# A change to a kernel

A Trainium2 kernel in Tile for eight cores. Each change is traced through the code before it is run; then its result is given, and at the end why.

## The inputs

From the reference program:

~~~python
kernel_name = 'mk_recurrent_d1_jaxref_r4_5c5fb3'
~~~

The reference program's inputs, by name, type and shape, before any split over the cores:

~~~text
L0_attn_x: bfloat16 [32, 512, 256]
L0_attn_x_proj_w: bfloat16 [64, 256]
L0_attn_dt_proj_w: bfloat16 [256, 32]
L0_attn_dt_proj_b: bfloat16 [256]
L0_attn_A_log: bfloat16 [256, 16]
L0_attn_D: bfloat16 [256]
L0_attn_x_proj_b_w: bfloat16 [64, 256]
L0_attn_dt_proj_b_w: bfloat16 [256, 32]
L0_attn_dt_proj_b_b: bfloat16 [256]
L0_attn_A_b_log: bfloat16 [256, 16]
L0_attn_D_b: bfloat16 [256]
L0_ffn_Wp1: bfloat16 [256, 128]
L0_ffn_bp1: bfloat16 [128]
L0_ffn_Wp2: bfloat16 [128, 8]
L0_ffn_bp2: bfloat16 [8]
L0_ffn_W1: bfloat16 [8, 256, 512]
L0_ffn_b1: bfloat16 [8, 512]
L0_ffn_W2: bfloat16 [8, 512, 256]
L0_ffn_b2: bfloat16 [8, 256]
L0_ffn_Wo: bfloat16 [256, 256]
L0_ffn_bo: bfloat16 [256]
~~~

## The kernel

This version passes the check below.

~~~python
import concourse.bass as bass
import concourse.tile as tile
from concourse import mybir
from concourse.kernels.custom_comms.mesh import tile_mesh_allgather_device
F32 = mybir.dt.float32
BF = mybir.dt.bfloat16
ACTF = mybir.ActivationFunctionType
ALU = mybir.AluOpType
ET = mybir.EngineType
NB, L, DI, NS, R = 4, 512, 256, 16, 32
P = "L0_attn_"
Q = "L0_ffn_"
LA = 12
CBN = 4
def input_shard_spec():
    return {"L0_attn_x": (("core_a", "core_b", "hbm"), None, None)}
def is_b(b, k, s):
    if b == 0 and k == 0 and s < 8:
        return False
    if b == 3 and k == 1 and s >= NS - 3:
        return False
    return s % 2 == 1
def kernel(tc, ins, outs):
    nc = tc.nc
    x_in, out = ins[P + "x"], outs[0]
    V, S, G, T, SY = nc.vector, nc.scalar, nc.gpsimd, nc.tensor, nc.sync
    from contextlib import ExitStack
    with ExitStack() as st:
        cst = st.enter_context(tc.sbuf_pool(name="cst", bufs=1))
        wk = st.enter_context(tc.sbuf_pool(name="wk", bufs=2))
        hp = st.enter_context(tc.sbuf_pool(name="hp", bufs=5))
        dgp = st.enter_context(tc.sbuf_pool(name="dgp", bufs=4))
        drp = st.enter_context(tc.tile_pool(name="drp", bufs=1, space=bass.MemoryType.DRAM))
        bxp = st.enter_context(tc.psum_pool(name="bxp", bufs=2))
        yp = st.enter_context(tc.psum_pool(name="yp", bufs=1))
        mp = st.enter_context(tc.psum_pool(name="mp", bufs=2))
        st.enter_context(tc.manual_schedule(engines={ET.PE, ET.Activation, ET.DVE, ET.Pool}))
        def ps(shape, dt=F32):
            return mp.tile(shape, dt, name="m", tag="m")
        xs = [cst.tile([128, 4, DI], BF, name="x%d" % b) for b in range(NB)]
        def ldx(b):
            SY.dma_start(out=xs[b][:], in_=x_in[b, :, :].rearrange("(j p) d -> p j d", p=128))
        xl = cst.tile([4, DI], BF, name="xl")
        pw = cst.tile([64, 2, DI], BF, name="pw")
        dtw = cst.tile([128, 2, 2, R], BF, name="dtw")
        al = cst.tile([128, 2, 2, NS], BF, name="al")
        dsm = cst.tile([128, 2, 2, 2], BF, name="dsm")
        wp1 = cst.tile([128, 2, 128], BF, name="wp1")
        wp2 = cst.tile([128, 8], BF, name="wp2")
        bp1 = cst.tile([128, 1], BF, name="bp1")
        bp2 = cst.tile([1, 8], BF, name="bp2")
        wo = cst.tile([128, 2, DI], BF, name="wo")
        bo = cst.tile([1, DI], BF, name="bo")
        ldx(0)
        S.dma_start(out=xl[:], in_=x_in[:, L - 1, :])
        names = (("dt_proj_w", "A_log", "D", "dt_proj_b"), ("dt_proj_b_w", "A_b_log", "D_b", "dt_proj_b_b"))
        S.dma_start(out=pw[:, 0, :], in_=ins[P + "x_proj_w"][:, :])
        SY.dma_start(out=dtw[:, :, 0, :], in_=ins[P + names[0][0]][:, :].rearrange("(h p) r -> p h r", p=128))
        S.dma_start(out=pw[:, 1, :], in_=ins[P + "x_proj_b_w"][:, :])
        SY.dma_start(out=dtw[:, :, 1, :], in_=ins[P + names[1][0]][:, :].rearrange("(h p) r -> p h r", p=128))
        S.dma_start(out=wp1[:], in_=ins[Q + "Wp1"][:, :].rearrange("(h p) d -> p h d", p=128))
        for k, (a, b_, c, d_) in enumerate(names):
            SY.dma_start(out=dsm[:, 1, k, :], in_=ins[P + d_][:].rearrange("(h p) -> p h", p=128))
        SY.dma_start(out=bp1[:], in_=ins[Q + "bp1"][:].unsqueeze(1))
        for k, (a, b_, c, d_) in enumerate(names):
            SY.dma_start(out=al[:, :, k, :], in_=ins[P + b_][:, :].rearrange("(h p) r -> p h r", p=128))
        SY.dma_start(out=wp2[:], in_=ins[Q + "Wp2"][:, :])
        SY.dma_start(out=bp2[:], in_=ins[Q + "bp2"][:].unsqueeze(0))
        for k, (a, b_, c, d_) in enumerate(names):
            SY.dma_start(out=dsm[:, 0, k, :], in_=ins[P + c][:].rearrange("(h p) -> p h", p=128))
        for b in range(1, NB):
            ldx(b)
        SY.dma_start(out=wo[:], in_=ins[Q + "Wo"][:, :].rearrange("(h p) d -> p h d", p=128))
        SY.dma_start(out=bo[:], in_=ins[Q + "bo"][:].unsqueeze(0))
        ones = cst.tile([128, 128], BF, name="ones")
        ident = cst.tile([128, 128], BF, name="ident")
        identf = cst.tile([128, 128], F32, name="identf")
        mhalf = cst.tile([128, 4], F32, name="mhalf")
        mvx = cst.tile([128, NB + 1, 4, 2], F32, name="mvx")
        rsx = cst.tile([128, NB + 1, 4], F32, name="rsx")
        pre = cst.tile([128, 1], F32, name="pre")
        V.memset(ones[:], 1.0)
        V.memset(mhalf[:], -0.5)
        V.memset(mvx[:], 1.0)
        S.activation(pre[:], mhalf[:, 0:1], ACTF.Gelu)
        G.affine_select(out=ident[:], in_=ones[:], pattern=[[1, 128]], compare_op=ALU.is_equal, fill=0.0, base=0, channel_multiplier=-1)
        G.tensor_copy(identf[:], ident[:])
        at = [cst.tile([128, 1025], BF, name="a%d" % i) for i in range(LA)]
        for t in at:
            G.memset(t[:, 0:1025:512], 0.0)
        def stats(b, js):
            bs = [wk.tile([128, 6], F32, name="bs", bufs=6) for _ in js]
            for q, j in zip(bs, js):
                V.bn_stats(q[:], xs[b][:, j, :])
            for q, j in zip(bs, js):
                V.bn_aggr(mvx[:, b, j, :], q[:])
        def rstd(b, n=4):
            v = wk.tile([128, 4], F32, name="ve")
            V.tensor_scalar(v[:, 0:n], mvx[:, b, 0:n, 1], 1e-5, None, ALU.add)
            G.tensor_tensor(rsx[:, b, 0:n], v[:, 0:n], mhalf[:, 0:n], ALU.pow)
        xn = {}
        def norm(b, j):
            if j == 0:
                xn[b] = wk.tile([128, 4, DI], BF, name="xn", tag="t2", bufs=3)
            V.tensor_scalar(xn[b][:, j, :], xs[b][:, j, :], mvx[:, b, j, 0:1], rsx[:, b, j:j + 1], ALU.subtract, ALU.mult)
        xnT = [cst.tile([128, 2, 512], BF, name="xnT%d" % b) for b in range(NB)]
        def tpose_pe(b):
            m = ps([128, 2, 4, 128], BF)
            for j in range(4):
                for h in range(2):
                    T.transpose(m[:, h, j, :], xn[b][:, j, h * 128:h * 128 + 128], ident[:])
            return m[:].rearrange("p h j t -> p h (j t)")
        Wd = [[cst.tile([128, 2, DI], BF, name="Wd%d%d" % (k, q)) for q in range(2)] for k in range(2)]
        pbT = cst.tile([128, 2, 64], BF, name="pbT")
        BC = [cst.tile([128, 4, 64], BF, name="BC%d" % b) for b in range(NB)]
        de = [[cst.tile([128, 2, 512], F32, name="de%d%d" % (b, k)) for k in range(2)] for b in range(NB)]
        uT = [[cst.tile([128, 4, DI], BF, name="uT%d%d" % (b, k)) for k in range(2)] for b in range(NB)]
        CTd = [drp.tile([32, 512], BF, name="CTd%d" % b) for b in range(NB)]
        dsf = cst.tile([128, 2, 2, 2], F32, name="dsf")
        gt = [cst.tile([128, 4, DI], BF, name="gt%d" % b) for b in range(NB)]
        def bc_pe(b):
            m = ps([128, 4, 64])
            for j in range(4):
                for h in range(2):
                    T.matmul(m[:, j, :], xnT[b][:, h, j * 128:j * 128 + 128], pbT[:, h, :], start=(h == 0), stop=(h == 1))
            return m
        def sp_pe(b, k, h):
            m = ps([128, 512])
            for q in range(2):
                for hi in range(2):
                    T.matmul(m[:], Wd[k][q][:, hi, h * 128:h * 128 + 128], xnT[b][:, hi, :], start=(q == 0 and hi == 0), stop=(q == 1 and hi == 1))
            return m
        def sp_act(m, b, k, h):
            S.activation(de[b][k][:, h, :], m[:], ACTF.Softplus, bias=dsf[:, 1, k, h:h + 1])
        def utr_pe(u):
            m = ps([128, 2, 4, 128], BF)
            for h in range(2):
                for j in range(4):
                    T.transpose(m[:, h, j, :], u[:, h, j * 128:j * 128 + 128], ident[:])
            return m
        def ut_out(b, k):
            return uT[b][k][:].rearrange("p j (h d) -> p h j d", h=2)
        def ct_pe(b):
            m = ps([32, 512])
            for h in range(2):
                T.matmul(m[:], pbT[:, h, 32:64], xnT[b][:, h, :], start=(h == 0), stop=(h == 1))
            return m
        def ct_act(m, b):
            ct = wk.tile([32, 512], BF, name="ct")
            S.activation(ct[:], m[:], ACTF.Copy)
            SY.dma_start(out=CTd[b][:], in_=ct[:])
        LR = NB
        bsl = wk.tile([128, 6], F32, name="bs", bufs=6)
        V.bn_stats(bsl[:4], xl[:])
        V.bn_aggr(mvx[:4, LR, 0, :], bsl[:4])
        rstd(LR, 1)
        stats(0, range(4))
        rstd(0)
        xln = cst.tile([4, DI], F32, name="xln")
        V.tensor_scalar(xln[:], xl[:], mvx[:4, LR, 0, 0:1], rsx[:4, LR, 0:1], ALU.subtract, ALU.mult)
        for q in range(10):
            m = ps([128, 128])
            for j in range(4):
                T.matmul(m[:], ones[:], ones[:], start=(j == 0), stop=(j == 3))
        m = ps([128, 2, 2, 32], BF)
        for h in range(2):
            for k in range(2):
                T.transpose(m[:, h, k, :], pw[32:64, k, h * 128:h * 128 + 128], ident[32:64, 32:64], tile_position=(32, 0))
        S.activation(pbT[:].rearrange("p h (q k s) -> p h k q s", q=2, k=2)[:, 0], m[:, 0].rearrange("p k (q s) -> p k q s", q=2), ACTF.Copy)
        S.activation(pbT[:].rearrange("p h (q k s) -> p h k q s", q=2, k=2)[:, 1], m[:, 1].rearrange("p k (q s) -> p k q s", q=2), ACTF.Copy)
        m = ps([32, 2, 2, 128], BF)
        for k in range(2):
            for h in range(2):
                T.transpose(m[:, k, h, :], dtw[:, h, k, :], ident[:])
        dtwT = cst.tile([32, 2, DI], BF, name="dtwT")
        S.activation(dtwT[:].rearrange("p k (h d) -> p k h d", h=2), m[:], ACTF.Copy)
        mw = []
        for k in range(2):
            m = ps([128, 2, DI])
            for hi in range(2):
                T.matmul(m[:, hi, :], pw[0:32, k, hi * 128:hi * 128 + 128], dtwT[:, k, :], start=True, stop=True)
            S.activation(Wd[k][0][:], m[:], ACTF.Copy)
            mw.append(m)
        G.tensor_copy(dsf[:, 1], dsm[:, 1])
        wp1f = cst.tile([128, 2, 128], F32, name="wp1f")
        G.tensor_copy(wp1f[:], wp1[:])
        bp1f = cst.tile([128, 1], F32, name="bp1f")
        G.tensor_copy(bp1f[:], bp1[:])
        V.tensor_tensor(Wd[0][1][:], mw[0][:], Wd[0][0][:], ALU.subtract)
        for j in range(4):
            norm(0, j)
        mt = tpose_pe(0)
        S.activation(xnT[0][:, 0, :], mt[:, 0, :], ACTF.Copy)
        V.tensor_copy(xnT[0][:, 1, :], mt[:, 1, :])
        V.tensor_tensor(Wd[1][1][:], mw[1][:], Wd[1][0][:], ALU.subtract)
        m = ps([128, 2, 4])
        for h in range(2):
            T.transpose(m[:, h, :], xln[:, h * 128:h * 128 + 128], identf[:4, :4])
        xlT = cst.tile([128, 2, 4], F32, name="xlT")
        V.tensor_copy(xlT[:], m[:])
        m = ps([128, 4])
        for h in range(2):
            T.matmul(m[:], wp1f[:, h, :], xlT[:, h, :], start=(h == 0), stop=(h == 1))
        gl = cst.tile([128, 4], F32, name="gl")
        S.activation(gl[:], m[:], ACTF.Gelu, bias=bp1f[:, 0:1])
        u = wk.tile([128, 2, 512], BF, name="u", tag="t2", bufs=3)
        sp_act(sp_pe(0, 0, 0), 0, 0, 0)
        V.tensor_tensor(u[:, 0], de[0][0][:, 0, :], xnT[0][:, 0, :], ALU.mult)
        sp_act(sp_pe(0, 0, 1), 0, 0, 1)
        V.tensor_tensor(u[:, 1], de[0][0][:, 1, :], xnT[0][:, 1, :], ALU.mult)
        mb = bc_pe(0)
        V.tensor_copy(BC[0][:], mb[:])
        mu = utr_pe(u)
        for h in range(2):
            V.tensor_copy(ut_out(0, 0)[:, h], mu[:, h])
        sp_act(sp_pe(0, 1, 0), 0, 1, 0)
        sp_act(sp_pe(0, 1, 1), 0, 1, 1)
        aneg = cst.tile([128, 2, 2, NS], F32, name="aneg")
        S.activation(aneg[:], al[:], ACTF.Exp)
        V.tensor_scalar(aneg[:], aneg[:], -1.0, None, ALU.mult)
        rt = {"W": {}}
        def consts():
            wp2f = cst.tile([128, 8], F32, name="wp2f")
            V.tensor_copy(wp2f[:], wp2[:])
            bp2f = cst.tile([1, 8], F32, name="bp2f")
            V.tensor_copy(bp2f[:], bp2[:])
            m = ps([1, 4, 8])
            for b in range(NB):
                T.matmul(m[:, b, :], gl[:, b:b + 1], wp2f[:], start=True, stop=True)
            V.tensor_copy(dsf[:, 0], dsm[:, 0])
            dsum = cst.tile([128, 2], F32, name="dsum")
            V.tensor_tensor(dsum[:], dsf[:, 0, 0, :], dsf[:, 0, 1, :], ALU.add)
            diagd = cst.tile([128, 2, 128], BF, name="diagd")
            for h in range(2):
                V.tensor_scalar(diagd[:, h, :], ident[:], dsum[:, h:h + 1], None, ALU.mult)
            rt["diagd"] = diagd
            yield
            lg = cst.tile([1, 4, 8], F32, name="lg")
            V.tensor_tensor(lg[:], m[:], bp2f[:].unsqueeze(1).to_broadcast([1, 4, 8]), ALU.add)
            mx = cst.tile([1, 4, 8], F32, name="mx")
            ix = cst.tile([1, 4, 8], mybir.dt.uint32, name="ix")
            for b in range(NB):
                V.max_with_indices(mx[:, b, :], ix[:, b, :], lg[:, b, :])
            rt["ix"] = ix
            bos = cst.tile([1, DI], BF, name="bos")
            V.tensor_scalar(bos[:], bo[:], 0.3, None, ALU.mult)
            rt["bos"] = bos
            yield
        def wload(b):
            e = nc.sync.value_load(rt["ix"][0:1, b, 0:1], min_val=0, max_val=7)
            w1 = wk.tile([128, 2, 512], BF, name="w1", bufs=3)
            w2 = wk.tile([128, 4, DI], BF, name="w2", bufs=3)
            b1 = cst.tile([128, 4], BF, name="b1_%d" % b)
            b2 = cst.tile([128, 2], BF, name="b2_%d" % b)
            SY.dma_start(out=w1[:], in_=ins[Q + "W1"][bass.ds(e, 1), :, :].rearrange("e (h p) f -> p (e h) f", p=128))
            SY.dma_start(out=w2[:], in_=ins[Q + "W2"][bass.ds(e, 1), :, :].rearrange("e (h p) f -> p (e h) f", p=128))
            SY.dma_start(out=b1[:], in_=ins[Q + "b1"][bass.ds(e, 1), :].rearrange("e (h p) -> p (e h)", p=128))
            SY.dma_start(out=b2[:], in_=ins[Q + "b2"][bass.ds(e, 1), :].rearrange("e (h p) -> p (e h)", p=128))
            b1f = cst.tile([128, 4], F32, name="b1f_%d" % b)
            b2f = cst.tile([128, 2], F32, name="b2f_%d" % b)
            rt["W"][b] = (w1, w2, b1f, b2f, b1, b2)
        hold = [False]
        state_done = set()
        def pipe(items):
            prev = None
            for pe, post in items:
                if prev:
                    prev[1](prev[0])
                prev = (pe(), post)
                yield
            prev[1](prev[0])
        def ut_items(b, k):
            u = wk.tile([128, 2, 512], BF, name="u", tag="t2", bufs=3)
            G.tensor_tensor(u[:], de[b][k][:], xnT[b][:], ALU.mult)
            return (lambda: utr_pe(u), lambda m: S.activation(ut_out(b, k), m[:], ACTF.Copy))
        def late_u(b, k):
            it = ut_items(b, k)
            yield
            yield
            yield from pipe([it])
        def background():
            yield from consts()
            u01 = ut_items(0, 1)
            for b in range(3):
                wload(b)
            yield from pipe([(lambda: ct_pe(0), lambda m: ct_act(m, 0))])
            yield
            yield from pipe([u01])
            for b in range(1, NB):
                stats(b, (0, 1))
                yield
                stats(b, (2, 3))
                yield
                rstd(b)
                yield
                if b > 1:
                    yield from tpc(b - 1)
                norm(b, 0)
                norm(b, 1)
                yield
                norm(b, 2)
                norm(b, 3)
                yield
            yield from tpc(NB - 1)
            hold[0] = True
            its = []
            for b in range(1, NB):
                for k in range(2):
                    for h in range(2):
                        its.append((lambda b=b, k=k, h=h: sp_pe(b, k, h), lambda m, b=b, k=k, h=h: sp_act(m, b, k, h)))
            yield from pipe(its)
            hold[0] = False
            state_done.add("de")
            yield
            yield from late_u(1, 0)
            for b in range(NB):
                yield from ffn(b)
                if b < NB - 1:
                    yield from late_u(b + 1, 1)
                if b < NB - 2:
                    yield from late_u(b + 2, 0)
        def tpc(b):
            def post(m):
                S.activation(xnT[b][:], m, ACTF.Copy)
            def bcpost(m):
                S.activation(BC[b][:], m[:], ACTF.Copy)
            yield from pipe([(lambda: tpose_pe(b), post)])
            yield from pipe([(lambda: bc_pe(b), bcpost), (lambda: ct_pe(b), lambda m: ct_act(m, b))])
        def ffn(b):
            if b == 1:
                wload(3)
            w1, w2, b1f, b2f, b1, b2 = rt["W"][b]
            G.tensor_copy(b1f[:], b1[:])
            G.tensor_scalar(b2f[:], b2[:], 0.3, 1.0, ALU.mult, ALU.mult)
            yield
            h1 = wk.tile([128, 4, 512], BF, name="h1", bufs=1)
            rr = wk.tile([128, 2, 512], BF, name="rr")
            def up(f):
                m = ps([128, 512])
                for h in range(2):
                    T.matmul(m[:], w1[:, h, f * 128:f * 128 + 128], xnT[b][:, h, :], start=(h == 0), stop=(h == 1))
                return m
            def down(q):
                m = ps([128, 512])
                for f in range(4):
                    T.matmul(m[:], w2[:, f, q * 128:q * 128 + 128], h1[:, f, :], start=(f == 0), stop=(f == 3))
                return m
            def gate_pe(i):
                m = ps([128, 2, DI])
                for jj in range(2):
                    j = i * 2 + jj
                    for q in range(2):
                        T.matmul(m[:, jj, :], rr[:, q, j * 128:j * 128 + 128], wo[:, q, :], start=(jj == 0 and q == 0), stop=False)
                    T.matmul(m[:, jj, :], ones[0:1, :], rt["bos"][:], start=False, stop=False)
                    for h in range(2):
                        T.matmul(m[:, jj, h * 128:h * 128 + 128], xnT[b][:, h, j * 128:j * 128 + 128], ident[:], start=False, stop=(jj == 1 and h == 1))
                return m
            tz = {}
            def gate_act(m, i):
                mm = m[:].rearrange("p a d -> p (a d)")
                th = wk.tile([128, 512], BF, name="th", tag="t1", bufs=6)
                zb = wk.tile([128, 512], BF, name="zb", tag="t1", bufs=6)
                S.activation(th[:], mm, ACTF.Tanh, scale=0.5)
                S.activation(zb[:], mm, ACTF.Copy)
                tz[i] = (th, zb)
            def gate_pool(i):
                th, zb = tz[i]
                go = gt[b][:, i * 2:i * 2 + 2, :].rearrange("p a d -> p (a d)")
                G.tensor_tensor(th[:], th[:], zb[:], ALU.mult)
                G.tensor_tensor(go, th[:], zb[:], ALU.add)
            hold[0] = True
            yield from pipe([(lambda f=f: up(f), lambda m, f=f: S.activation(h1[:, f, :], m[:], ACTF.Gelu, bias=b1f[:, f:f + 1])) for f in range(4)])
            hold[0] = False
            yield
            yield from pipe([(lambda q=q: down(q), lambda m, q=q: S.activation(rr[:, q, :], m[:], ACTF.Identity, scale=0.3, bias=b2f[:, q:q + 1])) for q in range(2)])
            yield
            yield from pipe([(lambda i=i: gate_pe(i), lambda m, i=i: gate_act(m, i)) for i in range(2)])
            yield
            gate_pool(0)
            yield
            yield
            gate_pool(1)
            yield
            state_done.add(b)
        units = [(b, k, s) for b in range(NB) for k in range(2) for s in range(NS)]
        n = len(units)
        bx_t, h_t, hT_t, pr_t, dgB, dgC, cbt, ys = {}, {}, {}, {}, {}, {}, {}, {}
        ep = [0]
        def exp():
            i = ep[0]
            b, k, s = units[i]
            o = 0 if k else 1
            for h in range(2):
                S.activation(at[i % LA][:, h * 512 + 1:h * 512 + 512], de[b][k][:, h, o:o + 511], ACTF.Exp, scale=aneg[:, h, k, s:s + 1])
            ep[0] += 1
        def pump(i, most):
            c = 0
            while ep[0] < n and ep[0] <= i + 1:
                exp()
                c += 1
            if hold[0]:
                return
            while ep[0] < n and ep[0] < i + LA and c < most and (ep[0] < 32 or "de" in state_done):
                exp()
                c += 1
        def diag(b, c, nm):
            d = dgp.tile([128, 4, 128], BF, name=nm)
            G.affine_select(out=d[:], in_=BC[b][:, :, c:c + 1].to_broadcast([128, 4, 128]), pattern=[[0, 4], [1, 128]], compare_op=ALU.is_equal, fill=0.0, base=0, channel_multiplier=-1)
            return d
        def mkB(i):
            if i < n:
                b, k, s = units[i]
                dgB[i] = diag(b, k * 16 + s, "dgB")
        def mkC(i):
            if i < n and not is_b(*units[i]):
                b, k, s = units[i]
                dgC[i] = diag(b, 32 + k * 16 + s, "dgC")
        def loadC(i):
            if i >= n or not is_b(*units[i]):
                return
            b, k, s = units[i]
            q = s // (2 * CBN)
            if (b, k, q) not in cbt:
                t = dgp.tile([128, CBN, 512], BF, name="cb", bufs=2)
                r0 = k * 16 + q * 2 * CBN
                src = CTd[b][r0 + 1:r0 + 2 * CBN:2, :]
                SY.dma_start(out=t[:], in_=src.unsqueeze(0).to_broadcast([128, CBN, 512]))
                cbt[b, k, q] = t
        def bx(i):
            if i >= n:
                return
            b, k, s = units[i]
            m = bxp.tile([128, 2, 512], F32, name="bx")
            bx_t[i] = m
            for h in range(2):
                for j in range(4):
                    T.matmul(m[:, h, j * 128:j * 128 + 128], uT[b][k][:, j, h * 128:h * 128 + 128], dgB[i][:, j, :], start=True, stop=True)
        def scan(i):
            b, k, s = units[i]
            h_t[i] = hp.tile([128, 1024], BF, name="h")
            x = bx_t[i][:].rearrange("p h t -> p (h t)")
            if k:
                V.tensor_tensor_scan(h_t[i][:][:, ::-1], at[i % LA][:, 1:1025][:, ::-1], x[:, ::-1], 0.0, ALU.mult, ALU.add)
            else:
                V.tensor_tensor_scan(h_t[i][:], at[i % LA][:, 0:1024], x, 0.0, ALU.mult, ALU.add)
        def tr(i):
            if is_b(*units[i]):
                return
            hT_t[i] = ps([128, 8, 128], BF)
            for j in range(8):
                T.transpose(hT_t[i][:, j, :], h_t[i][:, j * 128:j * 128 + 128], ident[:])
        def post(i):
            b, k, s = units[i]
            if is_b(b, k, s):
                p = hp.tile([128, 2, 512], BF, name="pr", bufs=3)
                c = cbt[b, k, s // (2 * CBN)][:, (s % (2 * CBN)) // 2, :]
                G.tensor_tensor(p[:], h_t[i][:].rearrange("p (h t) -> p h t", h=2), c.unsqueeze(1).to_broadcast([128, 2, 512]), ALU.mult)
                pr_t[i] = p
            else:
                t = hp.tile([128, 2, 4, 128], BF, name="hT", bufs=3)
                S.activation(t[:].rearrange("p h j d -> p (h j) d"), hT_t[i][:], ACTF.Copy)
                hT_t[i] = t
        def yinit(b):
            for q in range(2):
                ys[b, q] = yp.tile([128, 2, DI], F32, name="y%d" % q)
                for jj in range(2):
                    for h in range(2):
                        t0 = (q * 2 + jj) * 128
                        T.matmul(ys[b, q][:, jj, h * 128:h * 128 + 128], xnT[b][:, h, t0:t0 + 128], rt["diagd"][:, h, :], start=(jj == 0 and h == 0), stop=False)
        left = {b: n // NB for b in range(NB)}
        def cm(i):
            b, k, s = units[i]
            if left[b] == n // NB:
                yinit(b)
            left[b] -= 1
            for j in range(4):
                y = ys[b, j // 2][:, j % 2, :]
                stop = (left[b] == 0 and j % 2 == 1)
                if is_b(b, k, s):
                    for h in range(2):
                        T.matmul(y[:, h * 128:h * 128 + 128], pr_t[i][:, h, j * 128:j * 128 + 128], ident[:], start=False, stop=stop and h == 1)
                else:
                    T.matmul(y.rearrange("p (h d) -> p h d", h=2), dgC[i][:, j, :], hT_t[i][:, :, j, :], start=False, stop=stop)
        def final(b, q, eng):
            tmp = wk.tile([128, 512], F32, name="tmp")
            V.scalar_tensor_tensor(tmp[:], ys[b, q][:].rearrange("p a d -> p (a d)"), 0.5, gt[b][:, q * 2:q * 2 + 2, :].rearrange("p a d -> p (a d)"), ALU.mult, ALU.mult)
            og = wk.tile([128, 512], BF, name="og", tag="t1", bufs=6)
            eng.tensor_tensor(og[:], tmp[:], xs[b][:, q * 2:q * 2 + 2, :].rearrange("p a d -> p (a d)"), ALU.add)
            return og
        def gather(b, q, og):
            ev = wk.tile([128, 8, 512], BF, name="ev")
            tile_mesh_allgather_device(tc, ev[:], og[:], "R p f -> S p R f", replica_groups=[list(range(8))])
            for hf in range(2):
                SY.dma_start(out=out[:, :, :].rearrange("(r q) (j p) d -> q j p r d", q=4, p=128)[b, q * 2 + hf], in_=ev[:, :, hf * 256:hf * 256 + 256])
        exp()
        exp()
        for i in range(4):
            mkB(i)
        mkC(0)
        bx(0)
        bx(1)
        bg = background()
        post_ops = {}
        fin = {}
        pend = []
        for i in range(n):
            for f in post_ops.pop(i, []):
                f()
            mkB(i + 4)
            mkC(i + 1)
            loadC(i + 5)
            next(bg, None)
            if is_b(*units[i]) or 0 not in state_done:
                next(bg, None)
            pump(i, 2)
            scan(i)
            tr(i)
            bx(i + 2)
            pend.append((i + (3 if is_b(*units[i]) else 2), i))
            for e in [e for e in pend if e[0] <= i]:
                cm(e[1])
                pend.remove(e)
            post(i)
            b = units[i][0]
            if i % 32 == 31 and b < NB - 1:
                for q in range(2):
                    post_ops.setdefault(i + 4, []).append(lambda b=b, q=q: fin.__setitem__((b, q), final(b, q, G)))
                    post_ops.setdefault(i + 7 + 4 * q, []).append(lambda b=b, q=q: gather(b, q, fin[b, q]))
        for e in pend:
            cm(e[1])
        for _ in bg:
            raise AssertionError("background work left")
        b = NB - 1
        for q in range(2):
            gather(b, q, final(b, q, V))
~~~

## The check

Each version is built for the chip and then run in the instruction-level simulator with its race detector on. The run must end, and the outputs must be finite and agree with the reference within bounds. A version can fail by a data race, a semaphore race, a deadlock, NaN or inf, wrong values, a read of memory that it has not written, or a refusal by the build. The simulator fills memory that was never written with NaN and refuses most reads of bytes that still belong to an earlier tile. Tile gives a tile its slot at its first write; tiles of one tag take their slots in the order in which the code first writes them, while other ready work may be reordered; a deadlock over slots is found when the kernel is built.

## Change 1, to the kernel above

~~~diff
--- before.py
+++ after.py
@@ -10,16 +10,15 @@
 NB, L, DI, NS, R = 4, 512, 256, 16, 32
 P = "L0_attn_"
 Q = "L0_ffn_"
-LA = 12
-CBN = 4
+LA = 11
 def input_shard_spec():
     return {"L0_attn_x": (("core_a", "core_b", "hbm"), None, None)}
 def is_b(b, k, s):
-    if b == 0 and k == 0 and s < 8:
+    if b == 0 and k == 0 and s < 6:
         return False
-    if b == 3 and k == 1 and s >= NS - 3:
+    if b == NB - 1 and k == 1 and s >= NS - 3:
         return False
-    return s % 2 == 1
+    return s % 3 != 0
 def kernel(tc, ins, outs):
     nc = tc.nc
     x_in, out = ins[P + "x"], outs[0]
@@ -59,11 +58,11 @@
         S.dma_start(out=pw[:, 1, :], in_=ins[P + "x_proj_b_w"][:, :])
         SY.dma_start(out=dtw[:, :, 1, :], in_=ins[P + names[1][0]][:, :].rearrange("(h p) r -> p h r", p=128))
         S.dma_start(out=wp1[:], in_=ins[Q + "Wp1"][:, :].rearrange("(h p) d -> p h d", p=128))
-        for k, (a, b_, c, d_) in enumerate(names):
-            SY.dma_start(out=dsm[:, 1, k, :], in_=ins[P + d_][:].rearrange("(h p) -> p h", p=128))
         SY.dma_start(out=bp1[:], in_=ins[Q + "bp1"][:].unsqueeze(1))
         for k, (a, b_, c, d_) in enumerate(names):
             SY.dma_start(out=al[:, :, k, :], in_=ins[P + b_][:, :].rearrange("(h p) r -> p h r", p=128))
+        for k, (a, b_, c, d_) in enumerate(names):
+            SY.dma_start(out=dsm[:, 1, k, :], in_=ins[P + d_][:].rearrange("(h p) -> p h", p=128))
         SY.dma_start(out=wp2[:], in_=ins[Q + "Wp2"][:, :])
         SY.dma_start(out=bp2[:], in_=ins[Q + "bp2"][:].unsqueeze(0))
         for k, (a, b_, c, d_) in enumerate(names):
@@ -72,6 +71,12 @@
             ldx(b)
         SY.dma_start(out=wo[:], in_=ins[Q + "Wo"][:, :].rearrange("(h p) d -> p h d", p=128))
         SY.dma_start(out=bo[:], in_=ins[Q + "bo"][:].unsqueeze(0))
+        zt = wk.tile([128, 4, 512], BF, name="h1", bufs=1)
+        G.memset(zt[:], 0.0)
+        img = [drp.tile([16, 65536], BF, name="img%d" % k) for k in range(2)]
+        for k in (1, 0):
+            for q in range(4):
+                SY.dma_start(out=img[k][q * 4:q * 4 + 4, :].rearrange("c (p f) -> p c f", p=128), in_=zt[:])
         ones = cst.tile([128, 128], BF, name="ones")
         ident = cst.tile([128, 128], BF, name="ident")
         identf = cst.tile([128, 128], F32, name="identf")
@@ -82,7 +87,7 @@
         V.memset(ones[:], 1.0)
         V.memset(mhalf[:], -0.5)
         V.memset(mvx[:], 1.0)
-        S.activation(pre[:], mhalf[:, 0:1], ACTF.Gelu)
+        S.activation(pre[:], mhalf[:, 0:1], ACTF.Exp)
         G.affine_select(out=ident[:], in_=ones[:], pattern=[[1, 128]], compare_op=ALU.is_equal, fill=0.0, base=0, channel_multiplier=-1)
         G.tensor_copy(identf[:], ident[:])
         at = [cst.tile([128, 1025], BF, name="a%d" % i) for i in range(LA)]
@@ -149,6 +154,10 @@
             ct = wk.tile([32, 512], BF, name="ct")
             S.activation(ct[:], m[:], ACTF.Copy)
             SY.dma_start(out=CTd[b][:], in_=ct[:])
+        def warm(n):
+            m = ps([128, 128])
+            for j in range(n):
+                T.matmul(m[:], ones[:], ones[:], start=(j == 0), stop=(j == n - 1))
         LR = NB
         bsl = wk.tile([128, 6], F32, name="bs", bufs=6)
         V.bn_stats(bsl[:4], xl[:])
@@ -158,22 +167,23 @@
         rstd(0)
         xln = cst.tile([4, DI], F32, name="xln")
         V.tensor_scalar(xln[:], xl[:], mvx[:4, LR, 0, 0:1], rsx[:4, LR, 0:1], ALU.subtract, ALU.mult)
-        for q in range(10):
-            m = ps([128, 128])
-            for j in range(4):
-                T.matmul(m[:], ones[:], ones[:], start=(j == 0), stop=(j == 3))
+        warm(30)
         m = ps([128, 2, 2, 32], BF)
         for h in range(2):
             for k in range(2):
                 T.transpose(m[:, h, k, :], pw[32:64, k, h * 128:h * 128 + 128], ident[32:64, 32:64], tile_position=(32, 0))
-        S.activation(pbT[:].rearrange("p h (q k s) -> p h k q s", q=2, k=2)[:, 0], m[:, 0].rearrange("p k (q s) -> p k q s", q=2), ACTF.Copy)
-        S.activation(pbT[:].rearrange("p h (q k s) -> p h k q s", q=2, k=2)[:, 1], m[:, 1].rearrange("p k (q s) -> p k q s", q=2), ACTF.Copy)
+        for h in range(2):
+            S.activation(pbT[:].rearrange("p h (q k s) -> p h k q s", q=2, k=2)[:, h], m[:, h].rearrange("p k (q s) -> p k q s", q=2), ACTF.Copy)
         m = ps([32, 2, 2, 128], BF)
         for k in range(2):
             for h in range(2):
                 T.transpose(m[:, k, h, :], dtw[:, h, k, :], ident[:])
         dtwT = cst.tile([32, 2, DI], BF, name="dtwT")
         S.activation(dtwT[:].rearrange("p k (h d) -> p k h d", h=2), m[:], ACTF.Copy)
+        wp1f = cst.tile([128, 2, 128], F32, name="wp1f")
+        S.activation(wp1f[:], wp1[:], ACTF.Copy)
+        bp1f = cst.tile([128, 1], F32, name="bp1f")
+        S.activation(bp1f[:], bp1[:], ACTF.Copy)
         mw = []
         for k in range(2):
             m = ps([128, 2, DI])
@@ -181,17 +191,13 @@
                 T.matmul(m[:, hi, :], pw[0:32, k, hi * 128:hi * 128 + 128], dtwT[:, k, :], start=True, stop=True)
             S.activation(Wd[k][0][:], m[:], ACTF.Copy)
             mw.append(m)
+        aneg = cst.tile([128, 2, 2, NS], F32, name="aneg")
+        S.activation(aneg[:], al[:], ACTF.Exp)
         G.tensor_copy(dsf[:, 1], dsm[:, 1])
-        wp1f = cst.tile([128, 2, 128], F32, name="wp1f")
-        G.tensor_copy(wp1f[:], wp1[:])
-        bp1f = cst.tile([128, 1], F32, name="bp1f")
-        G.tensor_copy(bp1f[:], bp1[:])
-        V.tensor_tensor(Wd[0][1][:], mw[0][:], Wd[0][0][:], ALU.subtract)
+        G.tensor_scalar(aneg[:], aneg[:], -1.0, 1.0, ALU.mult, ALU.mult)
         for j in range(4):
             norm(0, j)
-        mt = tpose_pe(0)
-        S.activation(xnT[0][:, 0, :], mt[:, 0, :], ACTF.Copy)
-        V.tensor_copy(xnT[0][:, 1, :], mt[:, 1, :])
+        V.tensor_tensor(Wd[0][1][:], mw[0][:], Wd[0][0][:], ALU.subtract)
         V.tensor_tensor(Wd[1][1][:], mw[1][:], Wd[1][0][:], ALU.subtract)
         m = ps([128, 2, 4])
         for h in range(2):
@@ -203,21 +209,22 @@
             T.matmul(m[:], wp1f[:, h, :], xlT[:, h, :], start=(h == 0), stop=(h == 1))
         gl = cst.tile([128, 4], F32, name="gl")
         S.activation(gl[:], m[:], ACTF.Gelu, bias=bp1f[:, 0:1])
+        warm(8)
+        mt = tpose_pe(0)
+        S.activation(xnT[0][:, 0, :], mt[:, 0, :], ACTF.Copy)
+        V.tensor_copy(xnT[0][:, 1, :], mt[:, 1, :])
         u = wk.tile([128, 2, 512], BF, name="u", tag="t2", bufs=3)
         sp_act(sp_pe(0, 0, 0), 0, 0, 0)
         V.tensor_tensor(u[:, 0], de[0][0][:, 0, :], xnT[0][:, 0, :], ALU.mult)
+        mb = bc_pe(0)
+        V.tensor_copy(BC[0][:], mb[:])
         sp_act(sp_pe(0, 0, 1), 0, 0, 1)
         V.tensor_tensor(u[:, 1], de[0][0][:, 1, :], xnT[0][:, 1, :], ALU.mult)
-        mb = bc_pe(0)
-        V.tensor_copy(BC[0][:], mb[:])
+        sp_act(sp_pe(0, 1, 0), 0, 1, 0)
         mu = utr_pe(u)
         for h in range(2):
             V.tensor_copy(ut_out(0, 0)[:, h], mu[:, h])
-        sp_act(sp_pe(0, 1, 0), 0, 1, 0)
         sp_act(sp_pe(0, 1, 1), 0, 1, 1)
-        aneg = cst.tile([128, 2, 2, NS], F32, name="aneg")
-        S.activation(aneg[:], al[:], ACTF.Exp)
-        V.tensor_scalar(aneg[:], aneg[:], -1.0, None, ALU.mult)
         rt = {"W": {}}
         def consts():
             wp2f = cst.tile([128, 8], F32, name="wp2f")
@@ -248,8 +255,8 @@
             yield
         def wload(b):
             e = nc.sync.value_load(rt["ix"][0:1, b, 0:1], min_val=0, max_val=7)
-            w1 = wk.tile([128, 2, 512], BF, name="w1", bufs=3)
-            w2 = wk.tile([128, 4, DI], BF, name="w2", bufs=3)
+            w1 = wk.tile([128, 2, 512], BF, name="w1")
+            w2 = wk.tile([128, 4, DI], BF, name="w2")
             b1 = cst.tile([128, 4], BF, name="b1_%d" % b)
             b2 = cst.tile([128, 2], BF, name="b2_%d" % b)
             SY.dma_start(out=w1[:], in_=ins[Q + "W1"][bass.ds(e, 1), :, :].rearrange("e (h p) f -> p (e h) f", p=128))
@@ -260,7 +267,8 @@
             b2f = cst.tile([128, 2], F32, name="b2f_%d" % b)
             rt["W"][b] = (w1, w2, b1f, b2f, b1, b2)
         hold = [False]
-        state_done = set()
+        ready = {("de", 0)}
+        ffn_up = {}
         def pipe(items):
             prev = None
             for pe, post in items:
@@ -278,47 +286,45 @@
             yield
             yield
             yield from pipe([it])
+        def prep(b):
+            stats(b, (0, 1))
+            yield
+            stats(b, (2, 3))
+            yield
+            rstd(b)
+            yield
+            yield
+            for j in range(0, 4, 2):
+                norm(b, j)
+                norm(b, j + 1)
+                yield
+            yield from tpc(b)
+            ready.add(("BC", b))
+        def sp_items(b):
+            return [(lambda k=k, h=h: sp_pe(b, k, h), lambda m, k=k, h=h: sp_act(m, b, k, h)) for k in range(2) for h in range(2)]
         def background():
             yield from consts()
-            u01 = ut_items(0, 1)
-            for b in range(3):
-                wload(b)
+            wload(0)
             yield from pipe([(lambda: ct_pe(0), lambda m: ct_act(m, 0))])
-            yield
-            yield from pipe([u01])
-            for b in range(1, NB):
-                stats(b, (0, 1))
+            ready.add(("BC", 0))
+            yield from late_u(0, 1)
+            for b in range(NB):
+                if b < NB - 1:
+                    wload(b + 1)
+                    yield from prep(b + 1)
+                f = ffn(b)
+                f.send(None)
+                hold[0] = True
+                its = sp_items(b + 1) if b < NB - 1 else []
+                yield from pipe(its + ffn_up[b])
+                hold[0] = False
+                ready.add(("de", b + 1))
                 yield
-                stats(b, (2, 3))
-                yield
-                rstd(b)
-                yield
-                if b > 1:
-                    yield from tpc(b - 1)
-                norm(b, 0)
-                norm(b, 1)
-                yield
-                norm(b, 2)
-                norm(b, 3)
-                yield
-            yield from tpc(NB - 1)
-            hold[0] = True
-            its = []
-            for b in range(1, NB):
-                for k in range(2):
-                    for h in range(2):
-                        its.append((lambda b=b, k=k, h=h: sp_pe(b, k, h), lambda m, b=b, k=k, h=h: sp_act(m, b, k, h)))
-            yield from pipe(its)
-            hold[0] = False
-            state_done.add("de")
-            yield
-            yield from late_u(1, 0)
-            for b in range(NB):
-                yield from ffn(b)
+                if b < NB - 1:
+                    yield from late_u(b + 1, 0)
+                yield from f
                 if b < NB - 1:
                     yield from late_u(b + 1, 1)
-                if b < NB - 2:
-                    yield from late_u(b + 2, 0)
         def tpc(b):
             def post(m):
                 S.activation(xnT[b][:], m, ACTF.Copy)
@@ -327,12 +333,9 @@
             yield from pipe([(lambda: tpose_pe(b), post)])
             yield from pipe([(lambda: bc_pe(b), bcpost), (lambda: ct_pe(b), lambda m: ct_act(m, b))])
         def ffn(b):
-            if b == 1:
-                wload(3)
             w1, w2, b1f, b2f, b1, b2 = rt["W"][b]
             G.tensor_copy(b1f[:], b1[:])
             G.tensor_scalar(b2f[:], b2[:], 0.3, 1.0, ALU.mult, ALU.mult)
-            yield
             h1 = wk.tile([128, 4, 512], BF, name="h1", bufs=1)
             rr = wk.tile([128, 2, 512], BF, name="rr")
             def up(f):
@@ -359,29 +362,23 @@
             def gate_act(m, i):
                 mm = m[:].rearrange("p a d -> p (a d)")
                 th = wk.tile([128, 512], BF, name="th", tag="t1", bufs=6)
-                zb = wk.tile([128, 512], BF, name="zb", tag="t1", bufs=6)
                 S.activation(th[:], mm, ACTF.Tanh, scale=0.5)
-                S.activation(zb[:], mm, ACTF.Copy)
-                tz[i] = (th, zb)
-            def gate_pool(i):
-                th, zb = tz[i]
+                tz[i] = (th, mm)
+            def gate_mul(i):
+                th, mm = tz[i]
                 go = gt[b][:, i * 2:i * 2 + 2, :].rearrange("p a d -> p (a d)")
-                G.tensor_tensor(th[:], th[:], zb[:], ALU.mult)
-                G.tensor_tensor(go, th[:], zb[:], ALU.add)
-            hold[0] = True
-            yield from pipe([(lambda f=f: up(f), lambda m, f=f: S.activation(h1[:, f, :], m[:], ACTF.Gelu, bias=b1f[:, f:f + 1])) for f in range(4)])
-            hold[0] = False
+                V.scalar_tensor_tensor(go, th[:], 1.0, mm, ALU.add, ALU.mult)
+            ffn_up[b] = [(lambda f=f: up(f), lambda m, f=f: S.activation(h1[:, f, :], m[:], ACTF.Gelu, bias=b1f[:, f:f + 1])) for f in range(4)]
             yield
             yield from pipe([(lambda q=q: down(q), lambda m, q=q: S.activation(rr[:, q, :], m[:], ACTF.Identity, scale=0.3, bias=b2f[:, q:q + 1])) for q in range(2)])
             yield
-            yield from pipe([(lambda i=i: gate_pe(i), lambda m, i=i: gate_act(m, i)) for i in range(2)])
-            yield
-            gate_pool(0)
-            yield
-            yield
-            gate_pool(1)
-            yield
-            state_done.add(b)
+            for i in range(2):
+                m = gate_pe(i)
+                yield
+                gate_act(m, i)
+                yield
+                gate_mul(i)
+            ready.add(("gt", b))
         units = [(b, k, s) for b in range(NB) for k in range(2) for s in range(NS)]
         n = len(units)
         bx_t, h_t, hT_t, pr_t, dgB, dgC, cbt, ys = {}, {}, {}, {}, {}, {}, {}, {}
@@ -393,38 +390,46 @@
             for h in range(2):
                 S.activation(at[i % LA][:, h * 512 + 1:h * 512 + 512], de[b][k][:, h, o:o + 511], ACTF.Exp, scale=aneg[:, h, k, s:s + 1])
             ep[0] += 1
-        def pump(i, most):
-            c = 0
-            while ep[0] < n and ep[0] <= i + 1:
+        debt = [0.0]
+        def pump(i):
+            while ep[0] < n and ep[0] < i + LA and ("de", units[ep[0]][0]) in ready:
+                if ep[0] > i + 2 and (hold[0] or debt[0] + 1.22 > 2.4):
+                    break
                 exp()
-                c += 1
-            if hold[0]:
+                debt[0] += 1.22
+        def diag(b, c, d):
+            G.affine_select(out=d, in_=BC[b][:, :, c:c + 1].to_broadcast([128, 4, 128]), pattern=[[0, 4], [1, 128]], compare_op=ALU.is_equal, fill=0.0, base=0, channel_multiplier=-1)
+        def scatter(b, k):
+            assert ("BC", b) in ready
+            for j in range(4):
+                t = img[k][:]
+                dst = bass.AP(tensor=t.tensor, offset=t.offset + j * 128, ap=[[513, 128], [65536, 16]])
+                SY.dma_start(out=dst, in_=BC[b][:, j, k * 16:k * 16 + 16])
+        def mkB(i):
+            if i >= n or i in dgB:
                 return
-            while ep[0] < n and ep[0] < i + LA and c < most and (ep[0] < 32 or "de" in state_done):
-                exp()
-                c += 1
-        def diag(b, c, nm):
-            d = dgp.tile([128, 4, 128], BF, name=nm)
-            G.affine_select(out=d[:], in_=BC[b][:, :, c:c + 1].to_broadcast([128, 4, 128]), pattern=[[0, 4], [1, 128]], compare_op=ALU.is_equal, fill=0.0, base=0, channel_multiplier=-1)
-            return d
-        def mkB(i):
-            if i < n:
-                b, k, s = units[i]
-                dgB[i] = diag(b, k * 16 + s, "dgB")
+            b, k, s = units[i]
+            d = dgp.tile([128, 2, 4, 128], BF, name="dgB", bufs=6)
+            if b == 0 and k == 0:
+                for q in range(2):
+                    diag(b, k * 16 + s + q, d[:, q])
+            else:
+                SY.dma_start(out=d[:].rearrange("p q j t -> p q (j t)"), in_=img[k][s:s + 2, :].rearrange("q (p f) -> p q f", p=128))
+            dgB[i], dgB[i + 1] = d[:, 0], d[:, 1]
         def mkC(i):
             if i < n and not is_b(*units[i]):
                 b, k, s = units[i]
-                dgC[i] = diag(b, 32 + k * 16 + s, "dgC")
+                dgC[i] = dgp.tile([128, 4, 128], BF, name="dgC", bufs=4)
+                diag(b, 32 + k * 16 + s, dgC[i][:])
         def loadC(i):
             if i >= n or not is_b(*units[i]):
                 return
             b, k, s = units[i]
-            q = s // (2 * CBN)
+            q = s // 3
             if (b, k, q) not in cbt:
-                t = dgp.tile([128, CBN, 512], BF, name="cb", bufs=2)
-                r0 = k * 16 + q * 2 * CBN
-                src = CTd[b][r0 + 1:r0 + 2 * CBN:2, :]
-                SY.dma_start(out=t[:], in_=src.unsqueeze(0).to_broadcast([128, CBN, 512]))
+                t = dgp.tile([128, 2, 512], BF, name="cb", bufs=4)
+                r0 = k * 16 + 3 * q + 1
+                SY.dma_start(out=t[:], in_=CTd[b][r0:r0 + 2, :].unsqueeze(0).to_broadcast([128, 2, 512]))
                 cbt[b, k, q] = t
         def bx(i):
             if i >= n:
@@ -453,7 +458,7 @@
             b, k, s = units[i]
             if is_b(b, k, s):
                 p = hp.tile([128, 2, 512], BF, name="pr", bufs=3)
-                c = cbt[b, k, s // (2 * CBN)][:, (s % (2 * CBN)) // 2, :]
+                c = cbt[b, k, s // 3][:, s % 3 - 1, :]
                 G.tensor_tensor(p[:], h_t[i][:].rearrange("p (h t) -> p h t", h=2), c.unsqueeze(1).to_broadcast([128, 2, 512]), ALU.mult)
                 pr_t[i] = p
             else:
@@ -487,14 +492,15 @@
             og = wk.tile([128, 512], BF, name="og", tag="t1", bufs=6)
             eng.tensor_tensor(og[:], tmp[:], xs[b][:, q * 2:q * 2 + 2, :].rearrange("p a d -> p (a d)"), ALU.add)
             return og
+        evs = {}
         def gather(b, q, og):
             ev = wk.tile([128, 8, 512], BF, name="ev")
             tile_mesh_allgather_device(tc, ev[:], og[:], "R p f -> S p R f", replica_groups=[list(range(8))])
+            evs[b, q] = ev
+        def store(b, q):
             for hf in range(2):
-                SY.dma_start(out=out[:, :, :].rearrange("(r q) (j p) d -> q j p r d", q=4, p=128)[b, q * 2 + hf], in_=ev[:, :, hf * 256:hf * 256 + 256])
-        exp()
-        exp()
-        for i in range(4):
+                SY.dma_start(out=out[:, :, :].rearrange("(r q) (j p) d -> q j p r d", q=4, p=128)[b, q * 2 + hf], in_=evs[b, q][:, :, hf * 256:hf * 256 + 256])
+        for i in range(0, 4, 2):
             mkB(i)
         mkC(0)
         bx(0)
@@ -503,29 +509,41 @@
         post_ops = {}
         fin = {}
         pend = []
+        pump(0)
+        def at_step(i, f):
+            post_ops.setdefault(i, []).append(f)
+        at_step(6, lambda: scatter(0, 1))
+        for b in range(1, NB):
+            at_step(32 * b - 12, lambda b=b: scatter(b, 0))
+            at_step(32 * b + 2, lambda b=b: scatter(b, 1))
         for i in range(n):
+            debt[0] = max(0.0, debt[0] - 2.18)
             for f in post_ops.pop(i, []):
                 f()
-            mkB(i + 4)
+            for j in range(i // 2 * 2, i + (5 if i < 12 else 9), 2):
+                mkB(j)
             mkC(i + 1)
-            loadC(i + 5)
-            next(bg, None)
-            if is_b(*units[i]) or 0 not in state_done:
-                next(bg, None)
-            pump(i, 2)
+            loadC(i + 6)
+            pump(i)
             scan(i)
+            bx(i + 2)
             tr(i)
-            bx(i + 2)
             pend.append((i + (3 if is_b(*units[i]) else 2), i))
             for e in [e for e in pend if e[0] <= i]:
                 cm(e[1])
                 pend.remove(e)
             post(i)
+            if not is_b(*units[i]):
+                debt[0] += 0.9
+            for q in range(0 if i < 1 else 2 if hold[0] or is_b(*units[i]) else 1):
+                if next(bg, 0) is None:
+                    debt[0] += 0.45
             b = units[i][0]
             if i % 32 == 31 and b < NB - 1:
                 for q in range(2):
-                    post_ops.setdefault(i + 4, []).append(lambda b=b, q=q: fin.__setitem__((b, q), final(b, q, G)))
-                    post_ops.setdefault(i + 7 + 4 * q, []).append(lambda b=b, q=q: gather(b, q, fin[b, q]))
+                    at_step(i + 4, lambda b=b, q=q: fin.__setitem__((b, q), final(b, q, G)))
+                    at_step(i + 7 + 6 * q, lambda b=b, q=q: gather(b, q, fin[b, q]))
+                    at_step(i + 12 + 6 * q, lambda b=b, q=q: store(b, q))
         for e in pend:
             cm(e[1])
         for _ in bg:
@@ -533,3 +551,4 @@
         b = NB - 1
         for q in range(2):
             gather(b, q, final(b, q, V))
+            store(b, q)
~~~

### Trace

1. The diff in order.
   - `LA` goes from 12 to 11, `CBN` goes, and `is_b` becomes `s % 3 != 0` with the exception `s < 6`.
   - The `dsm` bias loads move after `al`.
   - `zt` (tag `h1`) and the DRAM tiles `img[k]` [16, 65536] are added, with eight zero-fill DMAs.
   - `pre` uses Exp. `warm` is added, and the `aneg`, `wp1f`, `bp1f` and xnT[0] preparation is reordered.
   - `w1`/`w2` drop to 2 slots. `ready`, `prep`, `sp_items` and a new `background` order appear.
   - `ffn` hands its up items over through `ffn_up`; the gate reads PSUM on Vector through `gate_mul`.
   - `pump` uses `debt`; `scatter` writes diagonals into `img`; `dgB` holds two units with 6 slots.
   - `loadC` uses groups of three states, tag `cb`, 4 slots.
   - `store` is split from `gather`. The main loop has new offsets: `loadC(i + 6)`, no background at i = 0, and one or two background items after `post`.

2. Zero fill. Each DMA takes `zt` [128, 4, 512] to four rows of `img[k]`, viewed as p, c, f with f = 65536/128 = 512. The shapes agree. `G.memset(zt[:], 0.0)` writes it first. The next `h1` tile is first written by the Gelu of ffn(0), which the tag's release puts behind the eight DMA reads.

3. Is the `scatter` address right? The image of one state is [128, 512] with element (p, j, t) at p*512 + j*128 + t. The diagonal t = p gives 513p + 128j. The AP has step 513 count 128, step 65536 count 16, offset 128j. The largest position in a row is 127*513 + 384 = 65535, so it stays inside. The source `BC[b][:, j, k*16:k*16+16]` is [128, 16], which matches.

4. Is `img` overwritten too early, or read too early?
   - scatter(b, 0) runs at step 32b-12. The last `mkB` of (b-1, 0), unit 32(b-1)+14, was traced by step 32(b-1)+12 at the latest, so the old image has been read in trace order.
   - The first `mkB` of unit 32b comes at step 32b-8, after the scatter.
   - scatter(b, 1) at 32b+2 precedes unit 32b+16, made at step 32b+8.
   - For b = 0, `range(i // 2 * 2, i + (5 if i < 12 else 9), 2)` stops at 14 when i = 11, and reaches 16 at i = 12. scatter(0, 1) is at step 6.

5. Does the assertion `("BC", b) in ready` hold? The background is counted by hand.
   - i = 0 takes no item (`range(0 if i < 1 ...)`).
   - i = 1 runs consts to its first yield, and i = 2 to its second.
   - i = 3 runs `wload(0)` and `ct_pe(0)`, then yields.
   - i = 4 runs `ct_act(m, 0)` and `ready.add(("BC", 0))`, before step 6.
   - Continuing, late_u(0, 1) ends at i = 7, and prep(1) takes the items up to about i = 12, well before step 20. The assertions for b = 0 and 1 hold.

6. The same count matters for `CTd[0]`, the DRAM tile that holds C transposed. Its only writer is `SY.dma_start(out=CTd[b][:], in_=ct[:])` inside `ct_act`, and for b = 0 that is traced at i = 4, after that step's `post`. Does any reader come earlier?
   - The reader is `SY.dma_start(out=t[:], in_=CTd[b][r0:r0 + 2, :]...)` in `loadC`.
   - i = 0 calls `loadC(6)`: 6 % 3 = 0, so `is_b` is False and it returns.
   - i = 1 calls `loadC(7)`: units[7] = (0, 0, 7). The exception covers only s < 6, and 7 % 3 = 1, so `is_b` is True. Then q = 2, `(0, 0, 2)` is not in `cbt`, r0 = 0 + 6 + 1 = 7, and the DMA reads rows 7 and 8 of `CTd[0]`.
   - `loadC(i + 6)` stands before the `next(bg, 0)` of the same step, and at i = 1 the background has not started at all.
   So the read is traced three steps before the only write.

7. Could an earlier writer or the scheduler close this? The preamble calls `bc_pe(0)` but no `ct_pe(0)`. Tile derives dependencies from the order of the accesses, so a read ahead of the write is at most a write-after-read edge: the write waits for the read. No order in which the build keeps that edge gives the read the data. `cbt[0, 0, 2]` is filled once, so unit 8 at i = 2 does not reload it.

8. How did the earlier version avoid this? With exception s < 8 and odd s, the first `is_b` unit was 9, reached by `loadC(i + 5)` at i = 4. Its background took two items per step from i = 0 on, so `ct_act(m, 0)` was traced in step 2 at the latest. The shift of `is_b` to s = 7, the look-ahead of 6 and the later, slower background together reverse the order.

9. Further uses. `loadC(10)` at i = 4 (10 % 3 = 1, rows 10 and 11) also runs before the `next` of i = 4, where `ct_act` stands, so it reads `CTd[0]` unwritten too. `loadC(13)` at i = 7 comes after the write. Units 7, 8, 10 and 11 would multiply `h_t` by unwritten bytes in `post`, and `cm` would add them into the y banks.

10. Remaining places, briefly.
   - Gate on `mp` with 2 slots: `gate_pe` holds one slot until `gate_mul` on Vector. A `tr` that wants that slot waits for `gate_mul`, and what stands before it on Vector is scans, whose `bx` was issued two steps earlier on PE. No cycle shows there.
   - `gate_mul` has one PSUM input (`mm`) and one SBUF input (`th`). The Trainium skill's PSUM page allows at most one PSUM tensor input to a VectorE instruction, so it is legal.
   - `dgB`: five pairs are live at most from i to i+8, under 6 slots.
   - `w1`/`w2` with 2 slots: wload(2) follows the end of ffn(0), so its slot is released.
   - Moved `aneg`: `al` is loaded before `S.activation(aneg[:], al[:], ...)`, and the negation on Pool precedes the first `exp`.

11. Weighing. Space, the scatter addresses and the slot turns close. The `CTd[0]` read at i = 1 does not: it depends only on the trace order and is certain on every schedule. It is met early, either as a read of a tile with no bytes yet or as NaN carried into `cb`; the later NaN in the outputs would be a consequence. The forecast is a read of memory never written, on `CTd[0]` rows 7 and 8.

Verdict before the run: it reads memory that it has not written, or goes out of bounds (chance of passing: 4 in 100).

### Result

The version produced NaN or inf.

~~~text
concourse.bass_interp.WorkerFailure: Worker process crashed during simulation: 1 (exit code 1), 2 (exit code 1), 3 (exit code 1), 4 (exit code 1), 5 (exit code 1), 6 (exit code 1), 7 (exit code 1), 8 (exit code 1)
Worker 1 raised bass_rust.NonfiniteError: CTd0_231 has 131072 nan elements, 100%
(The other workers' errors are in this exception's `raised`, and on stderr.)
~~~

## Trying a fix

Step 6 found it. `CTd0_231` is `CTd[0]`; 131072 is 128*2*512, the broadcast that `loadC(7)` reads at i = 1, every element NaN. The same slip at `loadC(10)`, step 9. The write must precede the main loop, so it moves to the preamble.

~~~diff
--- before.py
+++ after.py
@@ -226,4 +226,5 @@
             V.tensor_copy(ut_out(0, 0)[:, h], mu[:, h])
         sp_act(sp_pe(0, 1, 1), 0, 1, 1)
+        ct_act(ct_pe(0), 0)
         rt = {"W": {}}
         def consts():
@@ -306,5 +307,5 @@
             yield from consts()
             wload(0)
-            yield from pipe([(lambda: ct_pe(0), lambda m: ct_act(m, 0))])
+            yield
             ready.add(("BC", 0))
             yield from late_u(0, 1)
~~~

`pbT` and `xnT[0]` are written before the new line, so both early `loadC` reads follow the write of `CTd[0]`. The bare `yield` keeps every background count, hence the scatter assertions. The `m` and `ct` tiles are written and read in order, so no slot cycle appears and no space is added. For b = 1 the write falls at i = 12, before the read at i = 27. The risk left is a hidden fault in `img`, the gate or the output stores. Chance of passing: 72 in 100.

The patched version passed the check.

The pass confirms that the early reads of `CTd[0]` were the fault and that no second one lay behind them for this check; the patched version was not run on a chip. The patch cures it and keeps the new `is_b`. "The write must precede the main loop" is too strong: it need only precede `loadC(i + 6)` at i = 1. Batch 0's C product now stands ahead of the first scans in the trace instead of among them. Starting the background sooner is another place to mend.

## Why change 1 failed

The deciding rule is that Tile orders the accesses to a tile as the code traces them: a read traced before the only write cannot receive its data. The original had that order by its pace: its first reader was unit 9 at i = 4, and its background reached `ct_act` for b = 0 at i = 1.

On a chip (not run) the same DMA would bring whatever that DRAM held into `cb`, and `post` would multiply `h_t` by it: a real fault.

The trace in hindsight. The forecast named the right fault, a read of unwritten memory, though the check reported it under NaN or inf. Step 6 decided it, and step 9 added the reads for unit 10.

Step 11 left open how the read would be met; the result shows it as NaN in `CTd0` itself, before any output. The run also reached the simulator, so no `assert ("BC", b) in ready` failed during the build, which step 5 counted only for b = 0 and 1. The patched version passed with the same background counts, which bears out the slots and scatter addresses of steps 3, 4 and 10 as far as the check sees them.

To carry over. When a change alters which units use a loaded tile, the look-ahead of its load, or the pace of a generator that writes the source, count both sides step by step, and check for the first load of each source tile that its trace position follows the write, including the order within one step.
